# A change to a kernel

A Trainium2 kernel in raw Bass. Each change is traced through the code before it is run; then its result is given, and at the end why.

## The inputs

The reference program's inputs, by name, type and shape:

~~~text
x: float32 [4, 512, 256]
cond_1024: float32 [4, 256]
L0_cond_ln1_w: float32 [256]
L0_cond_ln1_b: float32 [256]
L0_cond_ln2_w: float32 [256]
L0_cond_ln2_b: float32 [256]
L0_cond_gamma_qkv: float32 [768]
L0_cond_gamma_attn_out: float32 [256]
L0_cond_w_qkv: float32 [256, 768]
L0_cond_b_qkv: float32 [768]
L0_cond_w_proj: float32 [256, 256]
L0_cond_b_proj: float32 [256]
L0_cond_w_fc1: float32 [256, 1024]
L0_cond_b_fc1: float32 [1024]
L0_cond_w_fc2: float32 [1024, 256]
L0_cond_b_fc2: float32 [256]
L0_cond_w_ada: float32 [256, 1536]
L0_cond_b_ada: float32 [1536]
L0_cond_gamma1: float32 [256]
L0_cond_gamma2: float32 [256]
~~~

## The kernel

This version passes the check below. Parts that the changes do not touch are left out, as marked.

~~~python
from contextlib import ExitStack
import concourse.bass as bass
from concourse import mybir
F32 = mybir.dt.float32
F32R = mybir.dt.float32r
I32 = mybir.dt.int32
ALU = mybir.AluOpType
ACT = mybir.ActivationFunctionType
AX = mybir.AxisListType
P = 128
B, N, C, H = 4, 512, 256, 16
D = C // H
MLP = 4 * C
KT = C // P
TT = N // P
NT = B * TT
G = 4
# ... lines 18 to 24 stand in the diff
GELU_SCALE = 0.7978845608028654
RSQRT_SEED = 1597463007.0
QROWS, MROWS = 3 * D, 2
# ... lines 28 to 31 left out
NCOLS = sum(n for _, n in COLS.values())
ROW_BV, ROW_GV, ROW_BP, ROW_B2 = range(4)
TROW_G1, TROW_GO, TROW_G2, TROW_AMSA, TROW_AMLP = range(5)
# ... lines 35 to 61 stand in the diff
    def count(*key):
        counts[key] = counts.get(key, 0) + 1
        return counts[key]
    def do(kind, *args):
        plan.append((kind, args))
    def fill(kind, *args, lo="pool", part=0, parts=1):
        if parts > 1:
            m = MATMULS[kind]
            do("part", kind, args, len(fills), m * part // parts, m * (part + 1) // parts)
            if part < parts - 1:
                return None
        eng = "act" if kind in ("turn1", "turn2", "qk", "maxrow", "fc1") else "dve"
        f = {"kind": kind, "args": args, "n": len(fills), "slot": len(fills) % RING,
             "eng": eng, "count": count("took", eng), "parted": parts > 1}
        if kind in ("turn1", "turn2", "qk"):
            f["split"] = count("split") - 1
            f["lo"], f["lo_count"] = lo, count("lo", lo)
        if kind == "fc1":
# ... lines 80 to 103 stand in the diff
    do("silu_wide")
    do("wq_lo")
    do("lo", fills[-1])
# ... lines 107 to 110 left out
    for t in range(TT):
        fill("v", 0, t)
    do("v_place", 0)
# ... lines 114 to 146 stand in the diff
            for t in range(TT):
                at(t0 + AHEAD["v"][t], "v", nb, t)
            for mt in range(2):
                for which in range(2):
                    at(t0 + AHEAD[f"qk{mt}"][which], "qk", nb, which, mt)
                at(t0 + AHEAD[f"qk_rows{mt}"][0], "qk_rows", nb, mt)
            at(t0 + AHEAD["residual1"][0], "residual1", nb)
# ... lines 154 to 199 stand in the diff
            position, _, kind, args = held.pop(0)
        else:
            timed.sort()
            position, _, kind, args = timed.pop(0)
        is_fill = kind in ("turn1", "turn2", "qk", "v", "proj", "fc1", "fc2", "max", "maxrow", "gate", "ada")
        if opened and is_fill:
            held.append((position, 0, kind, args))
# ... lines 207 to 219 stand in the diff
                at(position + k * FC2_EVERY, "more", kind, args, k)
        elif kind == "more":
            kind, args, k = args
            fill(kind, *args, part=k, parts=FC2_PARTS)
# ... lines 224 to 237 stand in the diff
def block_program(nc, x, cols, rows, trows, w_qkv, w_proj, w_fc1, w_fc2, w_ada, out):
    plan, fills = make_plan()
    def find(kind, *args):
        for f in fills:
            if f["kind"] == kind and f["args"] == args:
                return f
        raise KeyError((kind, args))
    with ExitStack() as ctx:
        def sb(name, shape, dt=F32):
            return ctx.enter_context(nc.sbuf_tensor(name, shape, dt))
        def sem(name):
            return ctx.enter_context(nc.semaphore(name))
# ... lines 250 to 254 left out
        QA = sb("QA", [P, H // 2, N], F32R)
        KA = sb("KA", [P, H // 2, N], F32R)
        QK = sb("QK", [P, 2, 2, N], F32R)
        PB = sb("PB", [P, 2, GH, N])
        VA = sb("VA", [P, TT, H, 2 * D])
        HT = sb("HT", [P, 2, KT, N], F32R)
        AH = sb("AH", [P, 2, KT, N], F32R)
        FULL = sb("FULL", [P, 2, N])
        NRM = sb("NRM", [P, TT, C])
        OS = sb("OS", [P, N])
        OC = sb("OC", [P, KT, N])
        LC = sb("LC", [P, KT, N])
# ... lines 267 to 274 left out
        VT = sb("VT", [P, TT, C])
# ... lines 276 to 283 stand in the diff
        adab1 = sb("adab1", [P, 12])
        silu = sb("silu", [P, 2 * B])
        tnh = sb("tnh", [P, 2 * B])
        LA = sb("LA", [P, 2, KT, B])
        LB = sb("LB", [P, 2, KT, B])
        lt = sb("lt", [P, KT, B])
        st6 = sb("st6", [P, TT, 6])
        mv = sb("mv", [P, TT, 2])
        ve = sb("ve", [P, TT])
        rs = sb("rs", [P, TT])
        rt = sb("rt", [P, TT])
        nmr = sb("nmr", [P, TT])
        with nc.sbuf_tensor("w_adaraw", [P, KT, 6 * C], F32) as w_adaraw, \
                nc.sbuf_tensor("silu_wide", [P, KT, B, P], F32) as silu_wide:
# ... lines 298 to 304 left out
        ST = [ctx.enter_context(nc.psum_tensor(f"ST{i}", [P, 2, N], F32)) for i in range(2)]
        SM = [ctx.enter_context(nc.psum_tensor(f"SM{i}", [P, N], F32)) for i in range(RING)]
        O = ctx.enter_context(nc.psum_tensor("O", [P, N], F32))
# ... lines 308 to 317 left out
        filled = sem("filled")
        rel = {"act": sem("act_took"), "dve": sem("dve_took")}
        stats_done, aggregated = sem("stats_done"), sem("aggregated")
        affine = sem("affine")
        seeded = sem("seeded")
        normed = {"pool": sem("pool_normed"), "dve": sem("dve_normed")}
        split = {"pool": sem("pool_split"), "dve": sem("dve_split")}
        qk_in = [sem("qk_in0"), sem("qk_in1")]
        mrow_in = [sem("mrow_in0"), sem("mrow_in1")]
        maxed = sem("maxed")
        v_biased, v_ready = sem("v_biased"), sem("v_ready")
        scored, exped, valued = sem("scored"), sem("exped"), sem("valued")
        o_copied, o_in = sem("o_copied"), sem("o_in")
        recip, attn_hi = sem("recip"), sem("attn_hi")
        attn_full = {"pool": sem("pool_attn_full"), "dve": sem("dve_attn_full")}
        attn_split = {"pool": sem("pool_attn_split"), "dve": sem("dve_attn_split")}
        gate_raw, gate_ready = sem("gate_raw"), sem("gate_ready")
        biased = sem("biased")
        x2_ready = sem("x2_ready")
        g_mid, g_tanh, g_full = map(sem, ("g_mid", "g_tanh", "g_full"))
        u_ready = {"pool": sem("pool_u_ready"), "dve": sem("dve_u_ready")}
# ... lines 339 to 344 stand in the diff
            if i == 0:
# ... lines 346 to 357 left out
        def write_gelu_lo(e, f):
            b, half, i = f["args"]
            u = [gelu_output(b, half)[:, k, 2 * i:2 * i + 2, :] for k in range(2)]
            e.wait_ge(g_full, f["gelu"] + 1)
            e.tensor_tensor(u[1], gelu_buffers(f)[1], u[0].bitcast(F32), ALU.subtract).then_inc(u_ready[f["ulo"]], 1)
# ... lines 363 to 370 stand in the diff
            e.tensor_tensor(OC[:, T, cs], OC[:, T, cs], LC[:, T, cs], ALU.mult).then_inc(attn_full[x["eng"]], 1)
        def divide_lo(e, x):
            T, cs = x["T"], slice(x["c"] * HALF, (x["c"] + 1) * HALF)
            e.wait_ge(attn_hi, x["n"] + 1)
# ... lines 375 to 400 stand in the diff
        def wait_division(e, sems, upto):
            for eng in sems:
# ... lines 403 to 409 stand in the diff
            for kind, a in plan:
# ... lines 411 to 430 left out
                if kind == "load_mlp":
                    sp.wait_ge(filled, find("ada", 1)["n"] + 1)
                    sp.wait_ge(filled, find("gate", B - 1, 1)["n"] + 1)
                    sp.dma_start(w_1raw[:, :, :], w_fc1.rearrange("(k p) n -> p k n", p=P)).then_inc(w1_in, 16)
                    sp.dma_start(w_2raw[:, :, :], w_fc2.rearrange("(k p) n -> p k n", p=P)).then_inc(w2_in, 16)
# ... lines 436 to 442 stand in the diff
                            for blk, hl in enumerate(parts):
                                sp.dma_start(
# ... lines 445 to 466 stand in the diff
                    sp.wait_ge(y_ready, k + 1)
                    sp.dma_start(out[b, t * P:(t + 1) * P, :], X[:, k, :]).then_inc(y_out, 16)
            sp.wait_ge(y_out, 16 * NT)
        @block.tensor
        def _(pe):
# ... lines 472 to 480 left out
            for kind, a in plan:
                if kind == "part" or kind == "fill" and not a[0]["parted"]:
# ... lines 483 to 501 left out
                    elif what == "gate":
# ... lines 503 to 506 left out
                        for k in range(KT):
# ... lines 508 to 518 stand in the diff
                        for k in range(KT):
                            wait_lo(pe, find("turn1", b, k))
# ... lines 521 to 523 left out
                    elif what == "v":
                        b, t = args
                        pe.wait_ge(wq_split, 1)
                        for k in range(KT):
                            wait_lo(pe, find("turn1", b, k))
# ... lines 529 to 556 stand in the diff
                            mm = products(ps[:, e * HALF:(e + 1) * HALF], lambda l, k: (w1_h, w1_l)[l][:, k, c0:c0 + P],
                                          lambda r, k: AH[:, r, k, half * HALF:(half + 1) * HALF],
                                          KT, 0, 3 * KT)
                    elif what == "fc2":
# ... lines 561 to 565 left out
                        mm = products(ps[:, 0:C], lambda l, k: u[:, l, k, c0:c0 + P],
                                      lambda r, k: (w2_h, w2_l)[r][:, k, :], FN, lo, hi)
                    if last_part:
# ... lines 569 to 602 stand in the diff
            for kind, a in plan:
                if kind == "setup":
                    act.wait_ge(cols_in, 16)
                    act.activation(tnh[:, :], col("cond", 0, 2 * B), ACT.Tanh, scale=0.5).then_inc(tanh_c, 1)
                    act.wait_ge(wq_in, 16)
                    act.activation(wqkv_h[:, :, :], w_qraw, ACT.Copy).then_inc(wq_hi, 1)
                if kind == "fill" and a[0]["eng"] == "act":
# ... lines 610 to 612 left out
                    if what in ("turn1", "turn2", "qk"):
                        if f["split"] >= 2:
                            wait_lo(act, next(x for x in fills if x.get("split") == f["split"] - 2))
                        if what == "qk":
# ... lines 617 to 619 left out
                            elif b >= 1:
                                act.wait_ge(qk_in[1], 16 * 12 * b)
# ... lines 622 to 643 stand in the diff
                        for x in reversed(fills[:f["n"]]):
# ... lines 645 to 651 stand in the diff
                                mm = act.activation(dst[:, e, :], ps[:, e * HALF:(e + 1) * HALF], func,
                                                    bias=col("fc1_b", 2 * i + e))
                        mm.then_inc(rel["act"], 1)
# ... lines 655 to 660 left out
                if kind == "scores":
# ... lines 662 to 665 left out
                    if s >= 2:
                        act.wait_ge(valued, s - 1)
                    act.activation(PB[:, s % 2, 2 * half:2 * half + 2, :], ST[half][:, :, :],
# ... lines 669 to 678 stand in the diff
                    raw, h, _l = weight_parts(i)
                    act.activation(h, raw, ACT.Copy).then_inc(w_hi, 1)
                if kind == "attn_hi":
                    x = a[0]
# ... lines 683 to 694 stand in the diff
                dve.wait_ge(dve_seq, done[0])
            def take(f):
                dve.wait_ge(filled, f["n"] + 1)
                return SM[f["slot"]]
            for kind, a in plan:
# ... lines 700 to 709 left out
                if kind == "fill" and a[0]["eng"] == "dve":
# ... lines 711 to 732 left out
                    elif what == "v":
# ... lines 734 to 736 left out
                        if b >= 1:
# ... lines 738 to 754 stand in the diff
                                ins = dve.tensor_copy(msv[:, :, half, 0, :], nmv[:, :, half, :])
                            link(ins)
# ... lines 757 to 759 left out
                            ins.then_inc(maxed, 1)
                    elif what == "proj":
                        b, t = args
# ... lines 763 to 783 stand in the diff
                if kind == "gelu_b":
                    f = a[0]
                    q = f["gelu"]
                    dve.wait_ge(rel["act"], f["count"])
# ... lines 788 to 820 left out
                if kind == "lo":
# ... lines 822 to 828 stand in the diff
                    if m == 0:
# ... lines 830 to 861 stand in the diff
                    divide(dve, a[0])
                if kind == "attn_lo" and a[0]["eng"] == "dve":
                    divide_lo(dve, a[0])
        @block.gpsimd
        def _(pool):
            seq = [0]
            def link(ins):
                seq[0] += 1
                ins.then_inc(pool_seq, 1)
                pool.wait_ge(pool_seq, seq[0])
            def lo(dst, full, hi):
                return pool.tensor_tensor(dst, full, hi.bitcast(F32), ALU.subtract)
            for kind, a in plan:
                if kind == "setup":
# ... lines 876 to 879 left out
                    pool.memset(MR[:, :].bitcast(F32), 1.0).then_inc(consts, 1)
                    pool.memset(VA[:, :, :, :], 1.0).then_inc(pool_seq, 1)
                    seq[0] += 1
# ... lines 883 to 899 stand in the diff
                    pool.wait_ge(w_hi, a[0] + 1)
                    raw, h, l = weight_parts(a[0])
                    lo(l, raw, h).then_inc(w_split, 1)
                if kind == "fill":
                    f = a[0]
                    what, args = f["kind"], f["args"]
# ... lines 906 to 912 stand in the diff
                            pool.wait_ge(trows_in, 16)
# ... lines 914 to 918 left out
                        pool.tensor_tensor(GATE[:, b, m, :], GATE[:, b, m, :], TR[:, TROW_G2 if m else TROW_G1, :],
                                           ALU.mult).then_inc(gate_ready, 1)
                if kind == "v_place":
# ... lines 922 to 928 stand in the diff
                                           VT[:, t, :].rearrange("p (h d) -> p h d", h=H),
                                           RW[:, ROW_GV, :].rearrange("p (h d) -> p h d", h=H),
                                           ALU.mult).then_inc(v_ready, 1)
# ... lines 932 to 968 left out
    ins = {k: nc.dram_tensor("in_" + k, v.shape, F32, kind="ExternalInput").ap() for k, v in arrays.items()}
# ... lines 970 to 973 left out
~~~

## The check

Each version is built for the chip and then run in the instruction-level simulator with its race detector on. The run must end, and the outputs must be finite and agree with the reference within bounds. A version can fail by a data race, a semaphore race, a deadlock, NaN or inf, wrong values, a read of memory that it has not written, or a refusal by the build. The simulator fills memory that was never written with NaN and refuses most reads of bytes that still belong to an earlier tile. The race detector takes semaphore waits and drains, with what follows from them, as order. Queue order serves between TensorE's matmuls and transposes, except in the row-tile case below; on another engine it does not order a compute instruction's write after an earlier compute instruction's read, whatever the distance. It also counts as data races, when nothing orders them, two engines on one PSUM bank and 32-partition quadrant, reads included; two matmuls from different row tiles of one tiling mode into one bank and quadrant; and two Pool instructions in which different Q7 cores both read or both write the same 16 partitions, the cores being counted from each operand's start partition. A wait on an engine's compute instruction covers its earlier compute instructions. Most reads of SBUF or PSUM bytes last written under another tensor's name are refused, padding included.

## Change 1, to the kernel above

~~~diff
--- before.py
+++ after.py
@@ -18,7 +18,8 @@
 GH = H // G
 FN = MLP // P
 HALF = N // 2
-STEPS = B * G * TT
+HB = 2 * B
+STEPS = HB * G * 2
 RING = 3
 EPS = 1e-6
 GELU_CUBIC = 0.044715
@@ -35,27 +36,26 @@
 SH_MSA, SC_MSA, G_MSA, SH_MLP, SC_MLP, G_MLP = range(6)
 MATMULS = {"qk": 3 * KT, "v": 3 * KT, "proj": 3 * KT, "fc1": 6 * KT, "fc2": 3 * FN}
 AHEAD = {
-    "turn1": (0.1, 0.5), "v": (1.1, 1.6, 2.1, 2.6), "qk0": (4.2, 4.7), "qk1": (15.1, 15.6),
-    "residual1": (3.9,), "qk_rows0": (7.99,), "qk_rows1": (16.9,)}
-STATS1, LN1 = (11.2, 11.4, 11.6, 11.8), 11.9
+    "turn1": (0.1, 0.5), "v": (1.1, 1.6, 2.1, 2.6), "qk0": (4.2, 4.7), "qk1": (14.3, 14.8),
+    "residual1": (12.5,), "qk_rows0": (12.4,), "qk_rows1": (15.9,)}
+STATS1, LN1 = (12.1, 12.3, 12.5, 12.7), 12.9
 BEHIND = {
-    "proj": (3.1, 3.35, 3.6, 3.85), "stats": (3.2, 3.45, 3.7, 3.95), "ln2": (4.0,),
-    "turn2": (5.4, 5.8), "residual2": (7.0,),
-    "fc1": (6.3, 7.1, 7.6, 8.3, 10.7, 11.1, 11.6, 12.3), "fc2": (9.4, 10.2, 13.6, 14.5)}
-GELU = (0.35, 0.7, 1.0)
-FC2_PARTS, FC2_EVERY = 3, 0.3
-RECIP = ((12.3, 12.8), (17.2, 17.7))
-DIVIDE = ((12.9, 13.4), (17.5, 18.0))
-ATTN_HI = ((13.3, 13.8), (17.9, 18.4))
-ATTN_LO = ((13.5, 14.0), (18.0, 18.5))
-GATES = (0.7, 1.2, 1.7, 2.3, 3.1, 3.7, 4.2, 5.2)
-ADA1, RESIDUAL_0, LOAD_MLP = 5.7, 8.0, 8.5
-WEIGHTS = (6.9, 11.9, 12.9, 13.9, 14.9)
-TAIL = {"proj": (3.0, 3.1, 3.2, 3.3), "ln2": (3.5,), "turn2": (4.0, 4.1), "residual2": (4.5,),
-        "fc1": (5.0, 5.5, 6.0, 7.0, 8.0, 9.0, 10.0, 11.0), "fc2": (9.9, 10.9, 14.0, 14.1)}
-TAIL_GELU = (0.6, 0.9, 1.2)
-MAXES, MAXROW = 3.0, 3.3
-TAIL_DVE_LO = tuple((B - 1) * FN + i for i in range(0, FN, 2))
+    "recip": (-2.5, 1.0), "divide": (-1.9, 1.3), "attn_hi": (-1.5, 1.6), "attn_lo": (-1.4, 1.7),
+    "proj": (2.2, 2.5), "stats": (2.3, 2.6), "ln2": (2.8,), "turn2": (3.7,), "residual2": (4.2,),
+    "fc1": (4.2, 4.7, 5.2, 5.7), "fc2": (7.0, 7.8)}
+GELU = (0.35, 0.5, 0.9)
+TAIL = {
+    "recip": (-2.5, 1.0), "divide": (-1.9, 1.1), "attn_hi": (-1.5, 1.2), "attn_lo": (-1.4, 1.3),
+    "proj": (2.2, 2.5), "stats": (2.3, 2.6), "ln2": (2.8,), "turn2": (3.7,), "residual2": (4.2,),
+    "fc1": (4.2, 4.7, 5.2, 5.7), "fc2": (7.0, 7.8)}
+TAIL_GELU = (0.35, 0.7, 1.1)
+FC2_PARTS, FC2_EVERY = 3, 0.06
+GATES = (0.7, 1.1, 1.5, 1.9, 2.4, 2.9, 3.4, 3.9)
+ADA1, RESIDUAL_0, LOAD_MLP = 4.4, 6.0, 4.8
+WEIGHTS = (5.0, 7.5, 8.5, 9.5, 10.5)
+SCORES1, VALUES = 0.33, 0.67
+MAX_START, MAXES, MAXROW = -0.7, 2.0, 1.36
+TAIL_DVE_LO = tuple(HB * FN // 2 - i for i in (4, 2))
 def make_plan():
     plan, fills = [], []
     counts = {}
@@ -80,24 +80,25 @@
             f["gelu"] = count("gelu") - 1
             f["ulo"] = "dve" if f["gelu"] in TAIL_DVE_LO else "pool"
             f["ulo_count"] = count("ulo", f["ulo"])
-            f["buffer"] = f["gelu"] % 2 if args[0] < B - 1 else 2 + f["gelu"] % 4
+            f["buffer"] = f["gelu"] % 2 if args[:2] < (B - 1, 1) else 2 + f["gelu"] % 4
         fills.append(f)
         plan.append(("fill", (f,)))
         return f
     def maxes(n):
-        b, g = divmod(n, G)
-        return [("max", b, g, j, t) for t in range(TT) for j in range(GH)]
-    def stats(m, b):
-        for t in range(TT):
+        return [("max", n, j, t) for t in range(2) for j in range(GH)]
+    def stats(m, b, tiles):
+        for t in tiles:
             do("stats", m, b, t)
-    def norm_tokens(m, b, eng="pool"):
-        do("ln", {"m": m, "b": b, "n": count("ln") - 1, "eng": eng, "count": count("ln", eng)})
-    def division(b, T, c, eng="pool"):
+    def norm_tokens(m, b, tiles, eng="pool"):
+        do("ln", {"m": m, "b": b, "tiles": tiles, "n": count("ln") - 1, "eng": eng,
+                  "count": count("ln", eng), "stats": counts.get("stats", 0) + len(tiles)})
+        counts["stats"] = counts.get("stats", 0) + len(tiles)
+    def division(b, c, T, eng="pool"):
         return {"b": b, "T": T, "c": c, "eng": eng, "count": count("division", eng),
                 "n": count("division") - 1}
     do("setup")
-    stats(0, 0)
-    norm_tokens(0, 0, "dve")
+    stats(0, 0, range(TT))
+    norm_tokens(0, 0, range(TT), "dve")
     fill("ada", 0)
     fill("turn1", 0, 0)
     fill("turn1", 0, 1, lo="dve")
@@ -114,33 +115,31 @@
     fill("qk", 0, 0, 1)
     fill("qk", 0, 1, 1)
     do("qk_rows", 0, 1)
-    stats(0, 1)
-    norm_tokens(0, 1)
+    stats(0, 1, range(TT))
+    norm_tokens(0, 1, range(TT))
     gates = [("gate", b, m) for b in range(B) for m in range(2)]
     for m in maxes(0):
         fill(*m)
-    fill("maxrow", 0, 0)
+    fill("maxrow", 0)
     timed = []
     def at(position, kind, *args):
-        timed.append((position, len(timed), kind, args))
+        timed.append((position, count("timed"), kind, args))
     for s in range(STEPS):
-        b, i = divmod(s, G * TT)
-        n, kt = divmod(s, TT)
+        n, kp = divmod(s, 2)
         at(s, "scores", s, 0)
-        at(s + 1 / 3, "scores", s, 1)
+        at(s + SCORES1, "scores", s, 1)
         if s >= 1:
-            at(s + 2 / 3, "values", s - 1)
-        if i == 0 and b >= 1:
-            at(s + 2 / 3, "v_place", b)
-        if kt == 0 and s >= 1:
-            at(s + 2 / 3, "attn_out", n - 1)
-        if kt == 0 and n + 1 < B * G:
+            at(s + VALUES, "values", s - 1)
+        if s % (4 * G) == 0 and s >= 1:
+            at(s + VALUES, "v_place", s // (4 * G))
+        if kp == 0 and s >= 1:
+            at(s + VALUES, "attn_out", n - 1)
+        if kp == 0 and n + 1 < HB * G:
             for k, m in enumerate(maxes(n + 1)):
-                at(s + (k + 0.5) * MAXES / (GH * TT), *m)
-            at(s + MAXROW, "maxrow", *divmod(n + 1, G))
+                at(s + MAX_START + (k + 0.5) * MAXES / (2 * GH), *m)
+            at(s + MAXROW, "maxrow", n + 1)
     for b in range(B):
-        t0 = b * G * TT
-        nb, pb = b + 1, b - 1
+        t0, nb = b * 4 * G, b + 1
         if nb < B:
             for k in range(KT):
                 at(t0 + AHEAD["turn1"][k], "turn1", nb, k)
@@ -154,46 +153,33 @@
         if nb + 1 < B:
             for t in range(TT):
                 at(t0 + STATS1[t], "stats", 0, nb + 1, t)
-            at(t0 + LN1, "norm_tokens", 0, nb + 1)
-        if b == 0:
-            for k, g in enumerate(gates):
-                at(GATES[k], *g)
-            at(ADA1, "ada", 1)
-            at(RESIDUAL_0, "residual1", 0)
-            at(LOAD_MLP, "load_mlp")
-            for k in range(5):
-                at(WEIGHTS[k], "weights", k)
-        for T in range(2):
-            for c in range(2):
-                if (b, T) < (B - 1, 1):
-                    at(t0 + RECIP[T][c], "recip", b, T, c)
-                    at(t0 + DIVIDE[T][c], "divide", b, T, c)
-        if pb >= 0:
-            for t in range(TT):
-                at(t0 + BEHIND["proj"][t], "proj", pb, t)
-                at(t0 + BEHIND["stats"][t], "stats", 1, pb, t)
-                at(t0 + BEHIND["fc2"][t], "fc2", pb, t)
-            at(t0 + BEHIND["ln2"][0], "norm_tokens", 1, pb)
-            for k in range(KT):
-                at(t0 + BEHIND["turn2"][k], "turn2", pb, k)
-            at(t0 + BEHIND["residual2"][0], "residual2", pb)
-            for k in range(FN):
-                at(t0 + BEHIND["fc1"][k], "fc1", pb, k // 4, k % 4)
-    last = B - 1
-    for position, kind, *args in (
-            (0.0, "values", STEPS - 1), (0.1, "attn_out", B * G - 1),
-            (1.0, "recip", last, 1, 0), (1.1, "divide", last, 1, 0), (1.3, "recip", last, 1, 1),
-            (1.7, "divide", last, 1, 1), (TAIL["ln2"][0], "norm_tokens", 1, last, "dve"),
-            (TAIL["residual2"][0], "residual2", last)):
-        at(STEPS + position, kind, *args)
-    for t in range(TT):
-        at(STEPS + TAIL["proj"][t], "proj", last, t)
-        at(STEPS + TAIL["proj"][t] + 0.01, "stats", 1, last, t)
-        at(STEPS + TAIL["fc2"][t], "fc2", last, t)
-    for k in range(KT):
-        at(STEPS + TAIL["turn2"][k], "turn2", last, k)
-    for k in range(FN):
-        at(STEPS + TAIL["fc1"][k], "fc1", last, k // 4, k % 4)
+            at(t0 + LN1, "norm_tokens", 0, nb + 1, range(TT))
+    for k, g in enumerate(gates):
+        at(GATES[k], *g)
+    at(ADA1, "ada", 1)
+    at(RESIDUAL_0, "residual1", 0)
+    at(LOAD_MLP, "load_mlp")
+    for k in range(5):
+        at(WEIGHTS[k], "weights", k)
+    at(STEPS, "values", STEPS - 1)
+    at(STEPS + 0.1, "attn_out", HB * G - 1)
+    last = (B - 1, 1)
+    for b in range(B):
+        for c in range(2):
+            t0, when = (2 * b + c + 1) * 2 * G, TAIL if (b, c) == last else BEHIND
+            tiles = range(2 * c, 2 * c + 2)
+            for T in range(2):
+                at(t0 + when["recip"][T], "recip", b, c, T)
+                at(t0 + when["divide"][T], "divide", b, c, T)
+            for k, t in enumerate(tiles):
+                at(t0 + when["proj"][k], "proj", b, t)
+                at(t0 + when["stats"][k], "stats", 1, b, t)
+                at(t0 + when["fc2"][k], "fc2", b, t)
+            at(t0 + when["ln2"][0], "norm_tokens", 1, b, tiles, "dve" if (b, c) == last else "pool")
+            at(t0 + when["turn2"][0], "turn2", b, c)
+            at(t0 + when["residual2"][0], "residual2", b, c)
+            for k in range(FN // 2):
+                at(t0 + when["fc1"][k], "fc1", b, c, k)
     opened, held = None, []
     while timed or held:
         if held and not opened:
@@ -207,13 +193,13 @@
         elif kind == "norm_tokens":
             norm_tokens(*args)
         elif kind == "divide":
-            b, T, c = args
-            tail = (b, T) == (last, 1)
-            x = division(*args, eng="dve" if tail else "pool")
+            b, c, T = args
+            when = TAIL if (b, c) == last else BEHIND
+            x = division(*args, eng="dve" if (b, c, T) == (*last, 1) else "pool")
             do("divide", x)
-            at(position + 0.3 if tail else b * G * TT + ATTN_HI[T][c], "attn_hi", x)
-            at(position + 0.5 if tail else b * G * TT + ATTN_LO[T][c], "attn_lo", x)
-        elif kind == "fc2" and FC2_PARTS > 1 and args[0] < last:
+            at(position + when["attn_hi"][T] - when["divide"][T], "attn_hi", x)
+            at(position + when["attn_lo"][T] - when["divide"][T], "attn_lo", x)
+        elif kind == "fc2" and FC2_PARTS > 1 and (args[0], args[1] // 2) != last:
             opened = args
             fill(kind, *args, part=0, parts=FC2_PARTS)
             for k in range(1, FC2_PARTS):
@@ -224,14 +210,15 @@
             if k == FC2_PARTS - 1:
                 opened = None
         elif is_fill:
-            tail_lo = "dve" if (kind, args) == ("turn2", (last, 1)) else "pool"
+            tail_lo = "dve" if (kind, args) == ("turn2", last) else "pool"
             f = fill(kind, *args, lo=tail_lo)
             if tail_lo == "dve":
                 at(position + 0.1, "lo", f)
             if kind == "fc1":
+                after = TAIL_GELU if args[:2] == last else GELU
                 for k, name in enumerate(("gelu_b", "gelu_c", "gelu_d")):
-                    at(position + (TAIL_GELU if args[0] == last else GELU)[k], name, f)
-                at(position + (TAIL_GELU if args[0] == last else GELU)[2] + 0.02, "gelu_lo", f)
+                    at(position + after[k], name, f)
+                at(position + after[2] + 0.02, "gelu_lo", f)
         else:
             do(kind, *args)
     return plan, fills
@@ -276,8 +263,8 @@
         PT = sb("PT", [P, C])
         ident = sb("ident", [P, P])
         MR = sb("MR", [2 * GH, N], F32R)
-        nm = sb("nm", [P, TT, GH])
-        ms = sb("ms", [P, TT, 2 * GH], F32R)
+        nm = sb("nm", [P, 2, GH])
+        ms = sb("ms", [P, 2, 2 * GH], F32R)
         PC = sb("PC", [P, NCOLS])
         qkb = sb("qkb", [P, 4])
         qkg = sb("qkg", [P, 4])
@@ -339,6 +326,10 @@
         y_ready, y_out = sem("y_ready"), sem("y_out")
         def col(name, i, n=1):
             return PC[:, COLS[name][0] + i:COLS[name][0] + i + n]
+        def group(n):
+            return n // (2 * G), n // G % 2, n % G
+        def tokens(c):
+            return slice(c * HALF, (c + 1) * HALF)
         def half_rows(h):
             return 64 * (h % 2)
         def weight_parts(i):
@@ -363,8 +354,12 @@
         def split_tile(f):
             if f["kind"] == "qk":
                 return [QK[:, f["args"][1], i, :] for i in range(2)]
-            t = HT if f["kind"] == "turn1" else AH
-            return [t[:, i, f["args"][1], :] for i in range(2)]
+            if f["kind"] == "turn2":
+                return [AH[:, i, :, f["args"][1] * HALF:(f["args"][1] + 1) * HALF] for i in range(2)]
+            return [HT[:, i, f["args"][1], :] for i in range(2)]
+        def full_tile(f):
+            t = FULL[:, f["split"] % 2, :]
+            return t.rearrange("p (k n) -> p k n", k=KT) if f["kind"] == "turn2" else t
         def divide(e, x):
             T, cs = x["T"], slice(x["c"] * HALF, (x["c"] + 1) * HALF)
             e.wait_ge(recip, x["n"] + 1)
@@ -375,26 +370,28 @@
             e.wait_ge(attn_full[x["eng"]], x["count"])
             e.tensor_tensor(AH[:, 1, T, cs], OC[:, T, cs], AH[:, 0, T, cs].bitcast(F32),
                             ALU.subtract).then_inc(attn_split[x["eng"]], 1)
-        def newton(e, link):
+        def newton(e, link, x):
+            ts = slice(x["tiles"][0], x["tiles"][-1] + 1)
             for _ in range(3):
-                link(e.tensor_tensor(rt[:, :], rs[:, :], rs[:, :], ALU.mult))
-                link(e.tensor_tensor(rt[:, :], rt[:, :], ve[:, :], ALU.mult))
-                link(e.tensor_scalar(rt[:, :], rt[:, :], -0.5, 1.5, ALU.mult, ALU.add))
-                link(e.tensor_tensor(rs[:, :], rs[:, :], rt[:, :], ALU.mult))
-            link(e.tensor_tensor(nmr[:, :], mv[:, :, 0], rs[:, :], ALU.mult))
-            link(e.tensor_scalar(nmr[:, :], nmr[:, :], -1.0, 0.0, ALU.mult, ALU.add))
+                link(e.tensor_tensor(rt[:, ts], rs[:, ts], rs[:, ts], ALU.mult))
+                link(e.tensor_tensor(rt[:, ts], rt[:, ts], ve[:, ts], ALU.mult))
+                link(e.tensor_scalar(rt[:, ts], rt[:, ts], -0.5, 1.5, ALU.mult, ALU.add))
+                link(e.tensor_tensor(rs[:, ts], rs[:, ts], rt[:, ts], ALU.mult))
+            link(e.tensor_tensor(nmr[:, ts], mv[:, ts, 0], rs[:, ts], ALU.mult))
+            link(e.tensor_scalar(nmr[:, ts], nmr[:, ts], -1.0, 0.0, ALU.mult, ALU.add))
         def write_normed(e, x):
             if x["n"] >= 1:
                 old = norms[x["n"] - 1]
-                e.wait_ge(filled, find(f"turn{old['m'] + 1}", old["b"], KT - 1)["n"] + 1)
-            for t in range(TT):
+                turned = ("turn2", old["b"], old["tiles"][0] // 2) if old["m"] else ("turn1", old["b"], KT - 1)
+                e.wait_ge(filled, find(*turned)["n"] + 1)
+            for t in x["tiles"]:
                 ins = e.tensor_scalar(NRM[:, t, :], X[:, x["b"] * TT + t, :], rs[:, t:t + 1], nmr[:, t:t + 1],
                                       ALU.mult, ALU.add)
             ins.then_inc(normed[x["eng"]], 1)
         norms = [a[0] for k, a in plan if k == "ln"]
         divisions = [a[0] for k, a in plan if k == "divide"]
-        def wait_normed(e, m, b):
-            x = next(x for x in norms if (x["m"], x["b"]) == (m, b))
+        def wait_normed(e, m, b, t):
+            x = next(x for x in norms if (x["m"], x["b"]) == (m, b) and t in x["tiles"])
             e.wait_ge(normed[x["eng"]], x["count"])
         def wait_lo(e, f):
             e.wait_ge(split[f["lo"]], f["lo_count"])
@@ -403,7 +400,7 @@
                 done = [x["count"] for x in divisions[:upto] if x["eng"] == eng]
                 if done:
                     e.wait_ge(sems[eng], done[-1])
-        res_order = [(k, a[0]) for k, a in plan if k in ("residual1", "residual2")]
+        res_order = [(k, *a) for k, a in plan if k in ("residual1", "residual2")]
         block = ctx.enter_context(nc.Block())
         @block.sync
         def _(sp):
@@ -436,7 +433,7 @@
                 if kind == "qk_rows":
                     b, mt = a
                     if b >= 1:
-                        sp.wait_ge(scored, 2 * ((b - 1) * G * TT + (8 if mt == 0 else 16)))
+                        sp.wait_ge(scored, 2 * ((b - 1) * 4 * G + (12 if mt == 0 else 16)))
                     for dst, which, parts in ((QA, 0, (0, 0, 1)), (KA, 1, (0, 1, 0))):
                         wait_lo(sp, find("qk", b, which, mt))
                         for half in range(2):
@@ -445,22 +442,23 @@
                                     dst[64 * half + D * blk:64 * half + D * (blk + 1), 4 * mt:4 * mt + 4, :].bitcast(F32),
                                     QK[64 * half:64 * half + 64, which, hl, :].bitcast(F32)).then_inc(qk_in[mt], 16)
                 if kind == "fill" and a[0]["kind"] == "maxrow":
-                    b, g = a[0]["args"]
+                    n = a[0]["args"][0]
+                    b, c, g = group(n)
                     sp.wait_ge(rel["act"], a[0]["count"])
                     for half in range(2):
-                        sp.dma_start(QA[64 * half + QROWS:64 * half + QROWS + MROWS, 2 * g:2 * g + 2, :].bitcast(F32),
-                                     MR[4 * half:4 * half + 4, :].bitcast(F32)).then_inc(mrow_in[g % 2], 16)
+                        sp.dma_start(QA[64 * half + QROWS:64 * half + QROWS + MROWS, 2 * g:2 * g + 2, tokens(c)].bitcast(F32),
+                                     MR[4 * half:4 * half + 4, tokens(n % 2)].bitcast(F32)).then_inc(mrow_in[n % 2], 16)
                 if kind == "attn_out":
                     n = a[0]
-                    b, g = divmod(n, G)
+                    b, c, g = group(n)
                     sp.wait_ge(o_copied, n + 1)
                     if g in (0, 2) and b >= 1:
-                        last_use = (b - 1) * 4 + (4 if g else 2)
+                        last_use = 2 * (2 * (b - 1) + c) + g // 2 + 1
                         wait_division(sp, attn_split, last_use)
                         wait_division(sp, attn_full, last_use)
                     part = slice(64 * (g % 2), 64 * (g % 2) + 64)
-                    sp.dma_start(OC[part, g // 2, :], OS[0:P:2, :]).then_inc(o_in, 16)
-                    sp.dma_start(LC[part, g // 2, :], OS[1:P:2, :]).then_inc(o_in, 16)
+                    sp.dma_start(OC[part, g // 2, tokens(c)], OS[0:P:2, tokens(n % 2)]).then_inc(o_in, 16)
+                    sp.dma_start(LC[part, g // 2, tokens(c)], OS[1:P:2, tokens(n % 2)]).then_inc(o_in, 16)
                 if kind == "fill" and a[0]["kind"] == "fc2":
                     b, t = a[0]["args"]
                     k = b * TT + t
@@ -508,11 +506,14 @@
                             mm = pe.matmul(ps[:, 0:C], silu_wide[:, k, b, :], w_adaraw[:, k, c0:c0 + C],
                                            start=(k == 0), stop=(k == KT - 1))
                     elif what in ("turn1", "turn2"):
-                        b, k = args
                         pe.wait_ge(consts, 2)
-                        wait_normed(pe, int(what[-1]) - 1, b)
-                        for t in range(TT):
-                            mm = pe.transpose(ps[:, t * P:(t + 1) * P], NRM[:, t, k * P:(k + 1) * P], ident[:, :])
+                        if what == "turn1":
+                            parts = [(t, args[1]) for t in range(TT)]
+                        else:
+                            parts = [(2 * args[1] + t, k) for k in range(KT) for t in range(2)]
+                        wait_normed(pe, int(what[-1]) - 1, args[0], parts[0][0])
+                        for at, (t, k) in enumerate(parts):
+                            mm = pe.transpose(ps[:, at * P:(at + 1) * P], NRM[:, t, k * P:(k + 1) * P], ident[:, :])
                     elif what == "qk":
                         b, which, mt = args
                         pe.wait_ge(wq_split, 1)
@@ -529,28 +530,27 @@
                         mm = products(ps[:, 0:C], lambda l, k: HT[:, l, k, t * P:(t + 1) * P],
                                       lambda r, k: (wqkv_h, wqkv_l)[r][:, k, 2 * C:3 * C], KT, lo, hi)
                     elif what == "max":
-                        b, g, j, t = args
+                        n, j, t = args
+                        b, c, g = group(n)
                         h = g * GH + j
-                        if (g % 2, j, t) == (0, 0, 0):
+                        if c == 0 and (g % 2, j, t) == (0, 0, 0):
                             pe.wait_ge(qk_in[g // 2], 16 * 12 * (b + 1))
-                        r = half_rows(h)
-                        mm = pe.matmul(ps[:, :], QA[r:r + QROWS, h // 2, t * P:(t + 1) * P],
+                        r, q0 = half_rows(h), (2 * c + t) * P
+                        mm = pe.matmul(ps[:, :], QA[r:r + QROWS, h // 2, q0:q0 + P],
                                        KA[r:r + QROWS, h // 2, :], start=True, stop=True)
                     elif what == "maxrow":
-                        b, g = args
-                        pe.wait_ge(maxed, b * G + g + 1)
-                        for t in range(TT):
+                        pe.wait_ge(maxed, args[0] + 1)
+                        for t in range(2):
                             mm = pe.transpose(ps[0:2 * GH, t * P:(t + 1) * P], ms[:, t, :].bitcast(F32), ident[:, :])
                     elif what == "proj":
                         b, t = args
-                        wait_division(pe, attn_split, 4 * b + 3 + t // 2)
+                        wait_division(pe, attn_split, 2 * (2 * b + t // 2) + 2)
                         pe.wait_ge(w_split, 1)
                         mm = products(ps[:, 0:C], lambda l, k: AH[:, l, k, t * P:(t + 1) * P],
                                       lambda r, k: (wp_h, wp_l)[r][:, k, :], KT, lo, hi)
                     elif what == "fc1":
                         b, half, i = args
-                        for k in range(KT):
-                            wait_lo(pe, find("turn2", b, k))
+                        wait_lo(pe, find("turn2", b, half))
                         pe.wait_ge(w_split, 3)
                         for e in range(lo // (3 * KT), hi // (3 * KT)):
                             c0 = (2 * i + e) * P
@@ -569,34 +569,38 @@
                         mm.then_inc(filled, 1)
                 if kind == "scores":
                     s, half = a
-                    b, i = divmod(s, G * TT)
-                    g, kt = divmod(i, TT)
-                    n = s // TT
+                    n, kp = divmod(s, 2)
+                    b, c, g = group(n)
                     if s >= 1:
                         pe.wait_ge(exped, 2 * (s - 1) + half + 1)
-                    if kt == 0 and half == 0:
-                        pe.wait_ge(mrow_in[g % 2], 32 * (n // 2 + 1))
+                    if kp == 0 and half == 0:
+                        pe.wait_ge(mrow_in[n % 2], 32 * (n // 2 + 1))
                         if n == 0:
                             pe.wait_ge(ones_in, 32)
                     for e in range(2):
                         h = g * GH + 2 * half + e
                         r = half_rows(h)
-                        mm = pe.matmul(ST[half][:, e, :], KA[r:r + QROWS + MROWS, h // 2, kt * P:(kt + 1) * P],
-                                       QA[r:r + QROWS + MROWS, h // 2, :], start=True, stop=True)
+                        for kt in range(2):
+                            k0 = (2 * kp + kt) * P
+                            mm = pe.matmul(ST[half][:, e, kt * HALF:(kt + 1) * HALF],
+                                           KA[r:r + QROWS + MROWS, h // 2, k0:k0 + P],
+                                           QA[r:r + QROWS + MROWS, h // 2, tokens(c)], start=True, stop=True)
                     mm.then_inc(scored, 1)
                 if kind == "values":
                     s = a[0]
-                    b, i = divmod(s, G * TT)
-                    g, kt = divmod(i, TT)
-                    n = s // TT
+                    n, kp = divmod(s, 2)
+                    b, c, g = group(n)
                     pe.wait_ge(exped, 2 * s + 2)
-                    if i == 0:
+                    if s % (4 * G) == 0:
                         pe.wait_ge(v_ready, TT * (b + 1))
-                    if kt == 0 and n >= 1:
+                    if kp == 0 and n >= 1:
                         pe.wait_ge(o_copied, n)
-                    for j in range(GH):
-                        mm = pe.matmul(O[2 * D * j:2 * D * (j + 1), :], VA[:, kt, g * GH + j, :],
-                                       PB[:, s % 2, j, :], start=(kt == 0), stop=(kt == TT - 1))
+                    for kt in range(2):
+                        for j in range(GH):
+                            mm = pe.matmul(O[2 * D * j:2 * D * (j + 1), tokens(n % 2)],
+                                           VA[:, 2 * kp + kt, g * GH + j, :],
+                                           PB[:, s % 2, j, kt * HALF:(kt + 1) * HALF],
+                                           start=(kp == 0 and kt == 0), stop=(kp == 1 and kt == 1))
                     mm.then_inc(valued, 1)
         @block.scalar
         def _(act):
@@ -622,22 +626,29 @@
                             act.wait_ge(silu_ready, 1)
                             i = 2 * which + mt
                             dst, bias, scale = QK[:, which, 0, :], qkb[:, i:i + 1], qkg[:, i:i + 1]
+                        elif what == "turn1":
+                            b, k = args
+                            act.wait_ge(affine, 1)
+                            dst = HT[:, 0, k, :]
+                            bias, scale = LB[:, 0, k, b:b + 1], LA[:, 0, k, b:b + 1]
+                        if what != "turn2":
+                            act.activation(full_tile(f), ps[:, :], ACT.Identity, bias=bias, scale=scale)
+                            act.activation(dst, ps[:, :], ACT.Identity, bias=bias, scale=scale).then_inc(rel["act"], 1)
                         else:
-                            b, k = args
-                            m = int(what[-1]) - 1
-                            act.wait_ge(affine, m + 1)
-                            dst = (HT, AH)[m][:, 0, k, :]
-                            bias, scale = LB[:, m, k, b:b + 1], LA[:, m, k, b:b + 1]
-                        act.activation(FULL[:, f["split"] % 2, :], ps[:, :], ACT.Identity, bias=bias, scale=scale)
-                        act.activation(dst, ps[:, :], ACT.Identity, bias=bias, scale=scale).then_inc(rel["act"], 1)
+                            b, c = args
+                            act.wait_ge(affine, 2)
+                            for dst in (full_tile(f), AH[:, 0, :, tokens(c)]):
+                                for k in range(KT):
+                                    ins = act.activation(dst[:, k, :], ps[:, tokens(k)], ACT.Identity,
+                                                         bias=LB[:, 1, k, b:b + 1], scale=LA[:, 1, k, b:b + 1])
+                            ins.then_inc(rel["act"], 1)
                     elif what == "maxrow":
-                        b, g = args
-                        n = b * G + g
-                        if n >= 1:
-                            act.wait_ge(mrow_in[(g - 1) % 2], 32 * ((n - 1) // 2 + 1))
+                        n = args[0]
+                        if n >= 2:
+                            act.wait_ge(mrow_in[n % 2], 32 * (n // 2))
                         else:
                             act.wait_ge(ones_in, 32)
-                        act.activation(MR[:, :], ps[0:2 * GH, :], ACT.Copy).then_inc(rel["act"], 1)
+                        act.activation(MR[:, tokens(n % 2)], ps[0:2 * GH, 0:HALF], ACT.Copy).then_inc(rel["act"], 1)
                     elif what == "fc1":
                         b, half, i = args
                         q = f["gelu"]
@@ -645,7 +656,7 @@
                             if x.get("buffer") == f["buffer"]:
                                 wait_gelu(act, x)
                                 break
-                        if b == B - 1:
+                        if f["buffer"] >= 2:
                             act.wait_ge(valued, STEPS)
                         for func, dst in zip((ACT.Identity, ACT.Square), gelu_buffers(f)):
                             for e in range(2):
@@ -669,10 +680,10 @@
                                    ACT.Exp).then_inc(exped, 1)
                 if kind == "attn_out":
                     n = a[0]
-                    act.wait_ge(valued, TT * (n + 1))
-                    if n >= 1:
-                        act.wait_ge(o_in, 32 * n)
-                    act.activation(OS[:, :], O[:, :], ACT.Copy).then_inc(o_copied, 1)
+                    act.wait_ge(valued, 2 * (n + 1))
+                    if n >= 2:
+                        act.wait_ge(o_in, 32 * (n - 1))
+                    act.activation(OS[:, tokens(n % 2)], O[:, tokens(n % 2)], ACT.Copy).then_inc(o_copied, 1)
                 if kind == "weights":
                     i = a[0]
                     act.wait_ge((wp_in, w1_in, w1_in, w2_in, w2_in)[i], 16)
@@ -683,12 +694,13 @@
                     b, T, cs = x["b"], x["T"], slice(x["c"] * HALF, (x["c"] + 1) * HALF)
                     act.wait_ge(attn_full[x["eng"]], x["count"])
                     if b >= 1:
-                        act.wait_ge(filled, find("fc1", b - 1, 1, 3)["n"] + 1)
+                        act.wait_ge(filled, find("fc1", b - 1, x["c"], 3)["n"] + 1)
                     act.activation(AH[:, 0, T, cs], OC[:, T, cs], ACT.Copy).then_inc(attn_hi, 1)
         @block.vector
         def _(dve):
             done = [0]
             seen_aggr = [0]
+            pt_used = None
             def link(ins):
                 done[0] += 1
                 ins.then_inc(dve_seq, 1)
@@ -738,17 +750,16 @@
                             dve.wait_ge(v_ready, TT * b)
                         dve.tensor_tensor(VT[:, t, :], ps[:, 0:C], RW[:, ROW_BV, :], ALU.add).then_inc(rel["dve"], 1)
                     elif what == "max":
-                        b, g, j, t = args
-                        n = b * G + g
+                        n, j, t = args
                         if (j, t) == (0, 0) and n >= 1:
                             dve.wait_ge(maxed, n)
                         pos = 2 * (j % 2) + j // 2
                         dve.tensor_reduce(nm[:, t, pos:pos + 1], ps[:, :], AX.X, ALU.max,
                                           negate=True).then_inc(rel["dve"], 1)
-                        if (j, t) == (GH - 1, TT - 1):
+                        if (j, t) == (GH - 1, 1):
                             dve.wait_ge(rel["dve"], f["count"])
                             if n >= 1:
-                                dve.wait_ge(filled, find("maxrow", *divmod(n - 1, G))["n"] + 1)
+                                dve.wait_ge(filled, find("maxrow", n - 1)["n"] + 1)
                             nmv = nm[:, :, :].rearrange("p t (a l) -> p t a l", a=2)
                             msv = ms[:, :, :].rearrange("p t (a s l) -> p t a s l", a=2, s=2)
                             for half in range(2):
@@ -763,21 +774,18 @@
                         dve.wait_ge(gate_ready, 2 * B)
                         dve.wait_ge(biased, res_order.index(("residual1", b)) + 1)
                         xt = X[:, b * TT + t, :]
-                        if t >= 1:
-                            dve.wait_ge(x2_ready, b * TT + t)
-                        elif b >= 1:
-                            dve.wait_ge(y_ready, b * TT)
+                        if pt_used:
+                            dve.wait_ge(*pt_used)
+                        pt_used = (x2_ready, b * TT + t + 1)
                         dve.tensor_tensor(PT[:, :], ps[:, 0:C], GATE[:, b, 0, :], ALU.mult).then_inc(rel["dve"], 1)
                         dve.wait_ge(rel["dve"], f["count"])
                         dve.tensor_tensor(xt, PT[:, :], xt, ALU.add).then_inc(x2_ready, 1)
                     elif what == "fc2":
                         b, t = args
                         k = b * TT + t
-                        dve.wait_ge(biased, res_order.index(("residual2", b)) + 1)
-                        if t == 0:
-                            dve.wait_ge(x2_ready, (b + 1) * TT)
-                        else:
-                            dve.wait_ge(y_ready, k)
+                        dve.wait_ge(biased, res_order.index(("residual2", b, t // 2)) + 1)
+                        dve.wait_ge(*pt_used)
+                        pt_used = (y_ready, k + 1)
                         dve.tensor_tensor(PT[:, :], ps[:, 0:C], GATE[:, b, 1, :], ALU.mult).then_inc(rel["dve"], 1)
                         dve.wait_ge(rel["dve"], f["count"])
                         dve.tensor_tensor(X[:, k, :], PT[:, :], X[:, k, :], ALU.add).then_inc(y_ready, 1)
@@ -822,7 +830,7 @@
                     f = a[0]
                     dve.wait_ge(rel["act"], f["count"])
                     h, l = split_tile(f)
-                    dve.tensor_tensor(l, FULL[:, f["split"] % 2, :], h.bitcast(F32),
+                    dve.tensor_tensor(l, full_tile(f), h.bitcast(F32),
                                       ALU.subtract).then_inc(split["dve"], 1)
                 if kind == "stats":
                     m, b, t = a
@@ -830,32 +838,33 @@
                         dve.wait_ge(x_in[b], 16)
                     else:
                         dve.wait_ge(x2_ready, TT * b + t + 1)
-                    if t == 0 and (m, b) != (0, 0):
+                    if seen_aggr[0]:
                         dve.wait_ge(aggregated, seen_aggr[0])
                     dve.bn_stats(st6[:, t, :], X[:, b * TT + t, :]).then_inc(stats_done, 1)
                 if kind == "ln":
                     x = a[0]
-                    dve.wait_ge(stats_done, TT * (x["n"] + 1))
+                    dve.wait_ge(stats_done, x["stats"])
+                    ts = slice(x["tiles"][0], x["tiles"][-1] + 1)
                     for e in range(x["n"]):
                         if e == x["n"] - 1:
                             dve.wait_ge(normed[norms[e]["eng"]], norms[e]["count"])
-                    for t in range(TT):
+                    for t in x["tiles"]:
                         ins = dve.bn_aggr(mv[:, t, :], st6[:, t, :])
                     ins.then_inc(aggregated, 1)
                     seen_aggr[0] += 1
                     dve.wait_ge(aggregated, seen_aggr[0])
-                    link(dve.tensor_scalar(ve[:, :], mv[:, :, 1], EPS, None, ALU.add))
-                    ins = dve.tensor_scalar(rs[:, :].bitcast(I32), ve[:, :].bitcast(I32), -0.5, RSQRT_SEED,
+                    link(dve.tensor_scalar(ve[:, ts], mv[:, ts, 1], EPS, None, ALU.add))
+                    ins = dve.tensor_scalar(rs[:, ts].bitcast(I32), ve[:, ts].bitcast(I32), -0.5, RSQRT_SEED,
                                             ALU.mult, ALU.add)
                     if x["eng"] == "pool":
                         ins.then_inc(seeded, 1)
                     else:
                         link(ins)
-                        newton(dve, link)
+                        newton(dve, link, x)
                         write_normed(dve, x)
                 if kind == "recip":
-                    b, T, c = a
-                    dve.wait_ge(o_in, 32 * (G * b + 2 * T + 2))
+                    b, c, T = a
+                    dve.wait_ge(o_in, 32 * (G * (2 * b + c) + 2 * T + 2))
                     cs = slice(c * HALF, (c + 1) * HALF)
                     dve.reciprocal(LC[:, T, cs], LC[:, T, cs]).then_inc(recip, 1)
                 if kind == "divide" and a[0]["eng"] == "dve":
@@ -883,17 +892,18 @@
                     pool.wait_ge(pool_seq, seq[0])
                 if kind == "ln" and a[0]["eng"] == "pool":
                     pool.wait_ge(seeded, a[0]["count"])
-                    newton(pool, link)
+                    newton(pool, link, a[0])
                     write_normed(pool, a[0])
                 if kind == "residual1" or kind == "residual2":
                     b, m = a[0], int(kind[-1]) - 1
-                    wait_normed(pool, m, b)
+                    tiles = range(2 * a[1], 2 * a[1] + 2) if m else range(TT)
+                    wait_normed(pool, m, b, tiles[0])
                     pool.wait_ge(gate_ready, 2 * b + m + 1)
-                    at = res_order.index((kind, b))
+                    at = res_order.index((kind, *a))
                     if at >= 1:
                         pool.wait_ge(biased, at)
                     link(pool.tensor_tensor(GB[:, :], GATE[:, b, m, :], RW[:, ROW_B2 if m else ROW_BP, :], ALU.mult))
-                    for t in range(TT):
+                    for t in tiles:
                         ins = pool.tensor_tensor(X[:, b * TT + t, :], X[:, b * TT + t, :], GB[:, :], ALU.add)
                     ins.then_inc(biased, 1)
                 if kind == "weights":
@@ -906,7 +916,7 @@
                     if f.get("lo") == "pool":
                         pool.wait_ge(rel["act"], f["count"])
                         h, l = split_tile(f)
-                        lo(l, FULL[:, f["split"] % 2, :], h).then_inc(split["pool"], 1)
+                        lo(l, full_tile(f), h).then_inc(split["pool"], 1)
                     if what == "gate":
                         b, m = args
                         if (b, m) == (0, 0):
@@ -922,7 +932,7 @@
                     b = a[0]
                     pool.wait_ge(rows_in, 16)
                     if b >= 1:
-                        pool.wait_ge(valued, G * TT * b)
+                        pool.wait_ge(valued, 4 * G * b)
                     for t in range(TT):
                         pool.wait_ge(rel["dve"], find("v", b, t)["count"])
                         pool.tensor_tensor(VA[:, t, :, 0:2 * D:2],
~~~

### Trace

1. Hunks in order.
- Constants: STEPS = 8*4*2 = 64; HB = 8; timing tables rewritten; TAIL_DVE_LO = (28, 30).
- make_plan: groups become n = (b, c, g), with c a half of the 512 queries. The second norm's stats and ln, turn2 and residual2 work per token pair; divisions become (b, c, T).
- nm, ms shrink to 2 tiles. New helpers `group`, `tokens`, `full_tile`.
- newton, write_normed, wait_normed take tiles.
- SP: qk_rows threshold; maxrow DMA from half of MR on `mrow_in[n % 2]`; attn_out DMA from half of OS on `o_in`.
- PE: turn2 as four transposes; max, maxrow, proj, fc1 indices; scores and values with two kt per step.
- ACT: turn2 in four activations; MR and OS halves with looser waits.
- DVE: maxes, `pt_used`, stats and ln slices, recip threshold. Pool: newton, residual2 tiles, v_place threshold.

2. Plan order. Is any consumer placed before its producer on one queue? Relative to a half-batch end E, proj is at 2.2 and 2.5, stats at 2.3 and 2.6, ln2 at 2.8, turn2 at 3.7, fc1 at 4.2 to 5.7, fc2 at 7.0 and 7.8. The fc2 parts span 0.12, so held fills lie only in E+7.0..7.12 and E+7.8..7.92, and no proj or turn falls there. For next batches, LN1 is at t0+12.9 and turn1 at t0+16.1; the ln2 uses are at t0+10.8 (turned at 11.7) and t0+18.8. NRM is reused in alternation, and write_normed waits `filled` of the previous turn. This closes.

3. ln counts. The first ln has stats 4 and the second 8; ln2(0, tiles 0-1) at 10.8 has 10, then LN1(batch 2) at 12.9 has 14. `dve.wait_ge(stats_done, x["stats"])` matches the number of stats planned before it. bn_stats waits `aggregated`, and ve/rs reuse waits `normed` of the previous ln. Closed.

4. QA/KA reuse. qk_rows for mt=0 overwrites heads of g=0,1. Their last scores are c=1, g=1: local n=5, local steps 10 and 11, so 12 steps and 24 `scored` increments; the line waits for 12 steps. mt=1 waits for 16. The last such score is at t0+15.33, before the rows at 15.9. Max group 8 starts at t0+13.425 on PE, after qk_rows at 12.4, whose needed score is at 11.33. No cycle.

5. Scores. ST[half][:, e, :] is one bank per e. h has parity e, so row tile 0 writes bank 0 and row tile 64 writes bank 1. Each kt half has start=True and is complete in one matmul; the second start clears bits but not data. exp reads the layout [e, kt, query], and values reads `kt * HALF`. Correct.

6. Values. O is one bank, each j is one quadrant of 32 partitions. start is only at kp=0, kt=0, stop at kp=1, kt=1. PE for group n waits `o_copied >= n`, so ACT has finished reading the other half before PE writes this bank; ACT waits `valued >= 2*(n+1)`. No bank collision.

7. MR halves. Maxrow 0 and 1 wait `ones_in`. For n=2, `mrow_in[0] >= 32` means both DMAs of group 0; group 1 uses the other semaphore, and group 2's DMAs follow this ACT instruction. So `32 * (n // 2)` has one set of increments that can meet it. PE's `32 * (n // 2 + 1)` is equally exact. Closed.

8. OS halves. The corresponding lines are `if n >= 2: act.wait_ge(o_in, 32 * (n - 1))`, then the copy into `OS[:, tokens(n % 2)]` with o_copied. SP does `sp.wait_ge(o_copied, n + 1)` and issues two DMAs, both `.then_inc(o_in, 16)`. Does the single o_in still identify a group?
- n=0: no o_in wait; DMAs of OC and LC go out, +32 when both land.
- n=1: no o_in wait either. ACT waits valued >= 4, which depends on o_copied >= 1, not on o_in. SP then issues two more DMAs. Four DMAs may be in flight on o_in.
- n=2: ACT waits o_in >= 32, meaning group 0 has left OS[:, 0:256]. One DMA of group 0 plus one of group 1 gives 32, as do partial counts of all four.
The old rule waited `32 * n` before each copy, so group n's DMAs were issued only after every earlier one had landed. The removed part of that wait was what kept the sets apart.

9. Does another order rescue it? Both groups' DMAs are on the SP queue, but the Trainium skill ("DMA: Bandwidth & Descriptors") states that completion is not FIFO per issuing engine and that two DMAs in flight on one semaphore let a later one's early completions fill the count. Between groups 0 and 1 SP executes only the o_copied wait and plan items such as maxrow DMAs, none of which waits on o_in. `wait_division` applies only for b >= 1. The recip for (0, 0, T=0) waits `o_in >= 32*2`; it is at position 5.5, after attn_out 1 at 4.67. The finding therefore stands: the o_in wait can be met by different increments.

10. Consequence: ACT's copy for n=2 may overwrite OS[:, 0:256] while group 0's DMA reads it. This is a possible data race, but it rests on the ambiguous wait.

11. Remaining places. OC/LC reuse: last_use = 2*(2(b-1)+c)+g//2+1 counts division (b-1, c, T) exactly in plan order. proj waits 2*(2b+t//2)+2 divisions, both T of its half. attn_hi waits fc1(b-1, c, 3), the last reader of that AH half. turn2's PSUM order is (k, t), matching `ps[:, tokens(k)]` and the 3-D view of FULL. PT: every writer waits the previous reader's semaphore through pt_used. v_place waits valued 16*b. load_mlp at 4.8 follows ada 1 at 4.4 and the last gate at 3.9. The gelu buffer and output bodies are left out and carry no finding.

12. Weighing. Indices, banks and plan order close. The one fault is structural and independent of values: two groups of DMAs outstanding on o_in, first met at attn_out 2. mrow_in has the same double buffering and is safe only because it alternates two semaphores. The expected first report is a semaphore race on o_in; the OS overwrite ranks second as its consequence.

Verdict before the run: it fails with a semaphore race (chance of passing: 12 in 100).

### Result

The version passed the check.

## Why change 1 passed

A near version failed with a data race:

~~~text
PsumBankConflict: PSUM bank conflict (core 0): PE WRITE(O) and the earlier Activation READ(O) both use PSUM bank 7, partitions 0-31, and nothing orders them: the earlier instruction is Activation instruction #27 and engine PE is only synchronized with Activation instructions through #26.
Prior Instruction I-4174 : ACT Activation wait:S[valued]>=2 out=[dt.float32@OS_set:[[512, 128], [1, 256]]] in=[dt.float32@O_set:[[512, 128], [1, 256]], 0, 1, 0] func=ActivationFunctionType.Copy  update:S[o_copied]++1
[cut]
~~~

From that version to this one:

~~~diff
--- before.py
+++ after.py
@@ -594,6 +594,6 @@
                     if s % (4 * G) == 0:
                         pe.wait_ge(v_ready, TT * (b + 1))
-                    if kp == 0 and n >= 2:
-                        pe.wait_ge(o_copied, n - 1)
+                    if kp == 0 and n >= 1:
+                        pe.wait_ge(o_copied, n)
                     for kt in range(2):
                         for j in range(GH):
~~~

The likeliest break was bank sharing in `O`. The change alternates its halves with `tokens(n % 2)`, but [P, N] in F32 is 2 KiB per partition, one PSUM bank, so disjoint columns give no protection.

In this version the first values matmuls of group n follow `if kp == 0 and n >= 1:` `pe.wait_ge(o_copied, n)`. ACT's copy of group n-1 has then finished before PE writes the bank. In the other direction, ACT waits `valued >= 2 * (n + 1)`.

The near version waited only `o_copied, n - 1` from n = 2, and not at all for n = 1. Its message shows the result: ACT's copy of 256 columns of `O`, waiting `valued>=2` (group 0), is instruction #27, and PE is synchronized only through #26. The prior copy waits for 2, so the conflicting PE write belongs to a later group, likely n = 1. The deciding rule, one bank and 32-partition quadrant for two engines, reads included, is stated by the check and by the PSUM skill page, which measured the error on trn2 even for disjoint columns. The near version would therefore be exposed to harm on a chip too (not run).

Both matmul groups in the bank are also safe: group n-1 is complete before group n's `start` clears bits.

The trace in hindsight. Steps 8 and 9 went wrong. Step 8 said that ACT's `valued >= 4` "depends on o_copied >= 1, not on o_in" and stopped there. Step 9 searched SP's waits and DVE's recip wait, but not PE's. Step 12 and the verdict carry the same error on: under the checker's order there is no fault on `o_in`, and alternating two semaphores is not the only thing that can keep such sets apart.

PE's own order was not followed. SP issues attn_out 0 at 2.67 and the maxrow 2 DMAs at 3.36. Scores step 4, at 4.0, waits `mrow_in[0] >= 64`. Values step 3 follows at 4.67, and only then come ACT's second copy and attn_out 1's DMAs. DVE's recip at 5.5 then waits `o_in >= 64` with only groups 0 and 1 issued, and PE's max at 6.425, before values step 5 at 6.67, waits for DVE's max at 5.675, which stands behind that recip, so groups 0 and 1 have landed before group 2 is issued. `o_in` is then exact, and step 10's `OS` overwrite closes the same way. The pattern repeats up to maxrow 31.

The `mrow_in` wait alone would not show it, by the DMA skill page: completion is not FIFO per issuing engine. The recip's wait takes the full count of both groups, so the trace's concern about a chip closes too (not run). Step 6 did close the bank risk correctly.

To carry over. When one buffer becomes two alternating halves, check PSUM ordering by bank and not by column, and before calling a shared DMA semaphore ambiguous follow every other wait, PE's included, that leads to the next issue; on a chip the completion of a later DMA that uses fewer SDMA engines does not prove an earlier one's.
